# A change to a kernel

A Trainium2 kernel in raw Bass. Each change is traced through the code before it is run; then its result is given, and at the end why.

## The inputs

From the reference program:

~~~python
kernel_name = 'mk_pixart_resid_d2_seqx_r8_f3f431'
~~~

The reference program's inputs, by name, type and shape:

~~~text
x: float32 [4, 512, 128]
cond_1024: float32 [4, 128]
ctx_1024: float32 [4, 77, 128]
mask_BxS_bf0: bool [4, 512]
mask_BxS2_bf0: bool [4, 77]
L0_xcond_q_mu: float32 [1, 1, 128]
L0_xcond_q_logsig: float32 [1, 1, 128]
L0_xcond_lnkv_g: float32 [128]
L0_xcond_lnkv_b: float32 [128]
L0_xcond_lnq_g: float32 [128]
L0_xcond_lnq_b: float32 [128]
L0_xcond_lnm_g: float32 [128]
L0_xcond_lnm_b: float32 [128]
L0_xcond_lnp_g: float32 [128]
L0_xcond_lnp_b: float32 [128]
L0_xcond_wk: float32 [128, 128]
L0_xcond_bk: float32 [128]
L0_xcond_wv: float32 [128, 128]
L0_xcond_bv: float32 [128]
L0_xcond_wq: float32 [128, 128]
L0_xcond_bq: float32 [128]
L0_xcond_wu: float32 [128, 128]
L0_xcond_bu: float32 [128]
L0_xcond_w1: float32 [128, 128]
L0_xcond_b1: float32 [128]
L0_xcond_w2: float32 [128, 128]
L0_xcond_b2: float32 [128]
L0_ffn_w_g: float32 [128, 8]
L0_ffn_c_fc: float32 [8, 128, 512]
L0_ffn_c_proj: float32 [8, 512, 128]
L1_xcond_n1_w: float32 [6, 256, 128]
L1_xcond_n1_b: float32 [6, 256]
L1_xcond_n2_w: float32 [6, 256, 128]
L1_xcond_n2_b: float32 [6, 256]
L1_xcond_n3_w: float32 [6, 256, 128]
L1_xcond_n3_b: float32 [6, 256]
L1_xcond_qkv_w: float32 [6, 384, 128]
L1_xcond_so_w: float32 [6, 128, 128]
L1_xcond_cq_w: float32 [6, 128, 128]
L1_xcond_ck_w: float32 [6, 128, 128]
L1_xcond_cv_w: float32 [6, 128, 128]
L1_xcond_co_w: float32 [6, 128, 128]
L1_xcond_f1_w: float32 [6, 512, 128]
L1_xcond_f1_b: float32 [6, 512]
L1_xcond_f2_w: float32 [6, 128, 512]
L1_xcond_f2_b: float32 [6, 128]
L1_ffn_ln1_w: float32 [128]
L1_ffn_ln1_b: float32 [128]
L1_ffn_w1: float32 [512, 128]
L1_ffn_b1: float32 [512]
L1_ffn_ln2_w: float32 [512]
L1_ffn_ln2_b: float32 [512]
L1_ffn_w2: float32 [128, 512]
L1_ffn_b2: float32 [128]
~~~

## The kernel

This version passes the check below. Parts that the changes do not touch are left out, as marked.

~~~python
from contextlib import ExitStack, contextmanager
import numpy as np
import concourse.bass as bass
from concourse import mybir
ALU = mybir.AluOpType
ACT = mybir.ActivationFunctionType
AX = mybir.AxisListType
F32 = mybir.dt.float32
BF16 = mybir.dt.bfloat16
I32 = mybir.dt.int32
U8 = mybir.dt.uint8
P = 128
B, S, D = 4, 512, 128
TB = S // P
T = B * TB
N_CTX = 77
NC_ALL = B * N_CTX
SLOT_STEPS = 3
EXPERTS, HID, TOP_K = 8, 512, 2
# ... lines 20 to 22 left out
LAYERS, HEADS, HD = 6, 16, 8
PAIRS = HEADS // 2
GROUPS = HEADS // 4
UNITS = B * GROUPS
# ... lines 27 to 31 left out
ROWS_HEAD = HD * PRODUCTS
ROW_MASK = 2 * ROWS_HEAD
ROW_SHIFT = ROW_MASK + 1
ROWS_MAX = ROW_SHIFT
ROWS_ALL = ROW_SHIFT + 6
# ... lines 37 to 48 left out
class Chain:
    def __init__(self, engine, sem):
        self.engine, self.sem, self.n = engine, sem, 0
    def link(self, instruction):
        self.n += 1
        instruction.then_inc(self.sem, 1)
        self.engine.wait_ge(self.sem, self.n)
# ... lines 56 to 58 left out
        last = dve.bn_stats(st.bn[:n, t, :], rows[:, t, :])
    chain.link(last)
    for t in range(tiles):
        last = dve.bn_aggr(st.mv[:n, t, :], st.bn[:n, t, :])
# ... lines 63 to 67 left out
    for _ in range(3):
        chain.link(dve.tensor_tensor(a, r, r, ALU.mult))
        chain.link(dve.scalar_tensor_tensor(out=a, in0=a, scalar=-0.5, in1=var, op0=ALU.mult, op1=ALU.mult))
        chain.link(dve.scalar_tensor_tensor(out=r, in0=a, scalar=1.5, in1=r, op0=ALU.add, op1=ALU.mult))
# ... lines 72 to 79 left out
        def sem(name):
            sems.append(ctx.enter_context(nc.semaphore(name)))
            return sems[-1]
# ... lines 83 to 88 left out
    ident, ident0, lnx, lnc, ctx_ps, ctx_sb, kv_ps, kv_sb = (sem(n) for n in (
        "identity", "identity_zero", "noise_ready", "ctx_normal", "ctx_turned", "ctx_copied", "kv_ready", "kv_copied"))
    sig, dch, pch = sem("sigma"), sem("prep_dve"), sem("prep_pool")
# ... lines 92 to 212 left out
def slot_step(nc, a, m, sem):
    names = ("sl_dve", "sl_hat", "sl_turned", "sl_qin", "sl_q_ps", "sl_q", "sl_logits", "sl_max", "sl_p", "sl_attn",
             "sl_upd", "sl_new", "sl_biased")
    (dch, hat, turned, qin, q_ps, q_sb, logits, mx, probs, attn, upd, new, biased) = [sem(n) for n in names]
    scale = float(np.float32(1.0) / np.float32(D ** -0.5))
    with nc.Block() as block:
        @block.gpsimd
        def _(pool):
            pool.wait_ge(hat, B)
            nc.gpsimd.tensor_tensor(m.state[:], m.state[:], m.rows0[:, 4:5, :].to_broadcast([P, T, D]), ALU.add).then_inc(biased, 1)
# ... lines 223 to 243 left out
        def _(act):
            for b in range(B):
                act.wait_ge(turned, b + 1)
                nc.scalar.activation(m.xnT[:, b, :], m.ps[:, b % 2, :], ACT.Identity, bias=m.cols0[:, 3:4],
                                     scale=m.cols0[:, 2:3]).then_inc(qin, 1)
                act.wait_ge(q_ps, b + 1)
                nc.scalar.activation(m.qT[:, b, :], m.ps[:, 2 + b % 2, :], ACT.Identity, bias=m.cols0[:, 8:9]).then_inc(q_sb, 1)
                act.wait_ge(mx, b + 1)
                nc.scalar.activation(m.attn[0:N_CTX, b, :], m.ps[0:N_CTX, 4 + b % 2, :], ACT.Exp, bias=m.negmx[0:N_CTX, b:b + 1],
                                     scale=scale, accum_out=m.psum_rows[0:N_CTX, b:b + 1]).then_inc(probs, 1)
        @block.vector
        def _(dve):
# ... lines 256 to 270 left out
            for t in range(T):
                dve.wait_ge(upd, t + 1)
                bank = 6 + t % TB % 2
# ... lines 274 to 277 left out
    (dch, hat, turned, hin, h_ps, h_sb, out_ps, added, normal, gained) = [sem(n) for n in names]
    with nc.Block() as block:
# ... lines 280 to 294 left out
        def _(act):
            for b in range(B):
                act.wait_ge(turned, b + 1)
                nc.scalar.activation(m.xnT[:, b, :], m.ps[:, b % 2, :], ACT.Identity, bias=m.cols0[:, 5:6],
                                     scale=m.cols0[:, 4:5]).then_inc(hin, 1)
                act.wait_ge(h_ps, b + 1)
                nc.scalar.activation(m.qT[:, b, :], m.ps[:, 2 + b % 2, :], ACT.Gelu, bias=m.cols0[:, 9:10]).then_inc(h_sb, 1)
        @block.gpsimd
        def _(pool):
            pool.wait_ge(hat, B)
            for b in range(B):
                last = nc.gpsimd.tensor_tensor(m.state[:, b * TB:(b + 1) * TB, :], m.state[:, b * TB:(b + 1) * TB, :],
                                               m.cond_rows[:, b:b + 1, :].to_broadcast([P, TB, D]), ALU.add)
            last.then_inc(added, 1)
# ... lines 309 to 328 left out
def route_tokens(nc, a, m, sem):
    (dch, hat, turned, xt, logit, first, second, counted, wg_in, gate) = [sem(n) for n in (
        "rt_dve", "rt_hat", "rt_turned", "rt_xT", "rt_logits", "rt_first", "rt_second", "rt_counted", "rt_wg", "rt_gate")]
    expd = sem("rt_exp")
    by_e = [P, T, EXPERTS]
    with nc.Block() as block:
        @block.sync
        def _(sp):
            sp.dma_start(m.wg[:], a["w_g"]).then_inc(wg_in, 16)
            sp.wait_ge(wg_in, 16)
        @block.tensor
        def _(pe):
# ... lines 341 to 346 left out
            for b in range(B):
                pe.wait_ge(xt, b + 1)
                for t in range(TB):
                    at = (b * TB + t) * EXPERTS
# ... lines 351 to 357 left out
        def _(act):
            for b in range(B):
                act.wait_ge(turned, b + 1)
                nc.scalar.copy(m.xnT[:, b, :], m.ps[:, b, :]).then_inc(xt, 1)
            act.wait_ge(gate, 1)
            nc.scalar.activation(m.gate[:], m.gate[:], ACT.Exp).then_inc(expd, 1)
# ... lines 364 to 414 left out
def expert_pair(nc, a, m, sem, pair):
    (w_in, h_ps, h_sb, o_ps, o_sb, share) = [sem(n) for n in (
        "ex_weights", "ex_h_ready", "ex_h", "ex_out_ready", "ex_added", "ex_share")]
    steps = [(u, b) for u in range(2) for b in range(B)]
    with nc.Block() as block:
        @block.sync
        def _(sp):
            for u in range(2):
                sp.dma_start(m.fc[:, u], a["c_fc"][pair * 2 + u]).then_inc(w_in, 16)
                sp.dma_start(m.proj[:, u], a["c_proj"][pair * 2 + u]).then_inc(w_in, 16)
            sp.wait_ge(w_in, 64)
# ... lines 426 to 451 left out
        def _(act):
            for i in range(len(steps)):
                if i >= 2:
                    act.wait_ge(o_ps, i - 1)
                for c in range(CH):
                    act.wait_ge(h_ps, i * CH + c + 1)
                    nc.scalar.activation(m.hT[:, i % 2, c, :], m.ps[:, (i * CH + c) % 4, :], ACT.Gelu).then_inc(h_sb, 1)
        @block.vector
        def _(dve):
            nc.vector.tensor_copy(m.share2[:], m.share[:, bass.ts(pair, 2), :]).then_inc(share, 1)
            dve.wait_ge(share, 1)
            for i, (u, b) in enumerate(steps):
# ... lines 464 to 466 left out
                for t in range(TB):
                    at = b * TB + t
# ... lines 469 to 472 left out
def begin_layers(nc, a, m, sem):
    dch, start = sem("bl_dve"), sem("bl_start")
    with nc.Block() as block:
        @block.vector
        def _(dve):
            chain = Chain(dve, dch)
            chain.link(nc.vector.tensor_tensor(m.x[:], m.x[:], m.state[:], ALU.add))
            row_statistics(dve, chain, m.x[:], T, D, m.st)
            for t in range(T):
                last = normalise(dve, m.state[:], m.x[:], t, m.st)
            last.then_inc(start, 1)
def w_of(m, name):
    lo, hi = COLS[name]
    return m.w[:, lo:hi]
def project(nc, a, m, sem, layer, cross):
    tag = "c" if cross else "s"
    (w_in, w_rest, ada_ps, ada, dch, hat, turned, xn, q_ps, read, rot, hi, low, mid, lo, v_ps, v_sb) = [
        sem(f"{tag}p_{n}") for n in ("weights", "weights_rest", "ada_ready", "ada", "dve", "hat", "turned", "xn", "qk_ready", "qk_read",
                                     "rotated", "high", "less_high", "middle", "low", "v_ready", "v")]
# ... lines 492 to 500 left out
    with nc.Block() as block:
        @block.sync
        def _(sp):
# ... lines 504 to 508 left out
            for i, (name, _, b) in enumerate(rounds):
                parts = m.parts[:, i % 4, :, 0:width(i)]
# ... lines 511 to 526 left out
        def _(pe):
# ... lines 528 to 545 left out
            for i, (name, swapped, b) in enumerate(rounds):
                bank, n = 2 * (i % 2), width(i)
# ... lines 548 to 564 left out
        def _(act):
            if cross:
                act.wait_ge(v_ps, 1)
                nc.scalar.copy(m.vcaug[0:N_CTX, :, :, 0:HD],
                               m.ps[0:N_CTX, 4, :].rearrange("n (b h d) -> n b h d", b=B, d=HD)).then_inc(v_sb, 1)
            act.wait_ge(ada, 1)
            for b in range(B):
                act.wait_ge(turned, b + 1)
                nc.scalar.activation(m.xnT[:, b, :], m.ps[:, 5 + b % 2, :], ACT.Identity, bias=m.ada[:, B + b:B + b + 1],
                                     scale=m.ada[:, b:b + 1]).then_inc(xn, 1)
            for i in range(len(rounds) + 1):
                if i < len(rounds):
# ... lines 577 to 579 left out
                    nc.scalar.copy(m.parts[:, i % 4, 0, 0:width(i)], m.rot[:, i % 2, 0:width(i)]).then_inc(hi, 1)
                if i < len(rounds) and rounds[i][0] == "k":
                    b = rounds[i][2]
                    act.wait_ge(v_ps, b + 1)
                    nc.scalar.copy(m.vaug[:, b, :, :, 0:HD], m.ps[:, 4, :].rearrange("p (t h d) -> p t h d", t=TB, d=HD)).then_inc(v_sb, 1)
                if i >= 1:
                    act.wait_ge(low, i)
                    nc.scalar.copy(m.parts[:, (i - 1) % 4, 1, 0:width(i - 1)], m.left[:, (i - 1) % 2, 0:width(i - 1)]).then_inc(mid, 1)
        @block.gpsimd
        def _(pool):
            for i in range(len(rounds) + 1):
                if i < len(rounds):
                    pool.wait_ge(hi, i + 1)
                    if i >= 2:
                        pool.wait_ge(lo, i - 1)
                    nc.gpsimd.tensor_tensor(m.left[:, i % 2, 0:width(i)], m.rot[:, i % 2, 0:width(i)], m.parts[:, i % 4, 0, 0:width(i)],
                                            ALU.subtract).then_inc(low, 1)
                if i >= 1:
                    j = i - 1
                    pool.wait_ge(mid, i)
                    nc.gpsimd.tensor_tensor(m.parts[:, j % 4, 2, 0:width(j)], m.left[:, j % 2, 0:width(j)], m.parts[:, j % 4, 1, 0:width(j)],
                                            ALU.subtract).then_inc(lo, 1)
        @block.vector
        def _(dve):
            chain = Chain(dve, dch)
            row_statistics(dve, chain, m.state[:], T, D, m.st)
            for b in range(B):
# ... lines 607 to 609 left out
                if b == 0:
# ... lines 611 to 614 left out
                    nc.vector.tensor_scalar(m.ada[:, B:2 * B], m.ps[:, 7, B:2 * B], m.cols[:, 2 * n_at + 1:2 * n_at + 2], None,
                                            ALU.add).then_inc(ada, 1)
            for i, (_, _, b) in enumerate(rounds):
                bank, n = 2 * (i % 2), width(i)
                x, y, r, t = m.ps[:, bank, 0:n], m.ps[:, bank + 1, 0:n], m.rot[:, i % 2, 0:n], m.swap[:, i % 2, 0:n]
                cos, sin = m.cos[:], m.sin[:]
                if b is None:
                    x, y, r, t = (v.rearrange("p (b n) -> p b n", b=B) for v in (x, y, r, t))
                    cos, sin = (v[:, 0:N_CTX].unsqueeze(1).to_broadcast([P, B, N_CTX]) for v in (m.cos, m.sin))
                dve.wait_ge(q_ps, i + 1)
                if i >= 2:
                    dve.wait_ge(low, i - 1)
                nc.vector.tensor_tensor(r, x, cos, ALU.mult)
# ... lines 628 to 655 stand in the diff
            def load(b):
# ... lines 657 to 664 stand in the diff
                    sp.dma_start(dst, src[u]).then_inc(kq[b % 2], 16)
                sp.dma_start(m.k6[ROW_MASK:ROW_MASK + 1, b % 2],
                             a["neg_mask"][b:b + 1, :].unsqueeze(1).to_broadcast([1, HEADS, S])).then_inc(kq[b % 2], 16)
            load(0)
            load(1)
            for n in range(UNITS):
                sp.wait_ge(mt_sb, n + 1)
# ... lines 672 to 698 stand in the diff
                    pe.wait_ge(*reader[0])
                reader[0] = (next_reader, count)
            def turn_maxima(n):
                pe.wait_ge(maxima, n + 1)
                take_aux(mt_sb, n + 1)
                for t in range(TB):
# ... lines 705 to 734 stand in the diff
                take_aux(inverted, n + 1)
                for t in range(TB):
                    last = nc.tensor.matmul(m.ps[:, aux, 4 * t:4 * t + 4], m.unit[:, n % 2, t * P:(t + 1) * P], m.pick_sums[:],
# ... lines 738 to 744 stand in the diff
                                               m.ident[:])
                last.then_inc(spread, 1)
            def project_out(b):
                pe.wait_ge(on, GROUPS * (b + 1))
                take_aux(added, b + 1)
                for t in range(TB):
                    for g in range(GROUPS):
# ... lines 752 to 778 stand in the diff
                act.wait_ge(mt_ps, n + 1)
# ... lines 780 to 831 stand in the diff
                    dve.wait_ge(o_ps, n // GROUPS)
                nc.vector.tensor_tensor(m.on[:, n % GROUPS, :], m.unit[:, n % 2, :], m.ps[:, aux, :], ALU.mult).then_inc(on, 1)
            def add_to_state(b):
# ... lines 835 to 857 stand in the diff
        @block.sync
        def _(sp):
            src = a["ctx_keys"].rearrange("(i u r) c (b n) -> u b (r c) i n", u=2, r=HD, b=B)
            for b in range(B):
                for u in range(2):
                    dst = m.kc6[u * ROWS_HEAD:(u + 1) * ROWS_HEAD, b].rearrange("r (i u) n -> r u i n", u=2)[:, u]
                    sp.dma_start(dst, src[u, b]).then_inc(got, 16)
            sp.wait_ge(got, 16 * 2 * B)
def feed_forward(nc, a, m, sem):
    (ada_ps, ada, dch, hat, turned, xn, h_ps, h_sb, o_ps, biased, added) = [sem(f"ff_{n}") for n in (
        "ada_ready", "ada", "dve", "hat", "turned", "xn", "h_ready", "h", "out_ready", "biased", "added")]
    w1, w2 = w_of(m, "f1"), w_of(m, "f2")
    with nc.Block() as block:
        @block.tensor
        def _(pe):
# ... lines 873 to 883 left out
            def up(b):
                pe.wait_ge(xn, b + 1)
                for c in range(CH):
# ... lines 887 to 889 left out
                    nc.tensor.matmul(m.ps[:, n % 4, :], w1[:, c * P:(c + 1) * P], m.xnT[:, b, :], start=True, stop=True).then_inc(h_ps, 1)
            def down(b):
                pe.wait_ge(h_sb, (b + 1) * CH)
                if b >= 2:
                    pe.wait_ge(added, b - 1)
# ... lines 895 to 898 left out
                last.then_inc(o_ps, 1)
# ... lines 900 to 909 left out
        def _(act):
            act.wait_ge(ada, 1)
            def scale_shift(b):
                act.wait_ge(turned, b + 1)
                nc.scalar.activation(m.xnT[:, b, :], m.ps[:, 6 + b % 2, :], ACT.Identity, bias=m.ada[:, B + b:B + b + 1],
                                     scale=m.ada[:, b:b + 1]).then_inc(xn, 1)
# ... lines 916 to 927 left out
        def _(pool):
            pool.wait_ge(hat, B)
            nc.gpsimd.tensor_tensor(m.state[:], m.state[:], m.f2b[:].unsqueeze(1).to_broadcast([P, T, D]), ALU.add).then_inc(biased, 1)
# ... lines 931 to 946 left out
def quantised_block(nc, a, m, sem):
    (w_in, dch, wabs, wsum, wq, q1, q1_ps, q1T, h_ps, h_in, h_sb, q2, q2_ps, q2T, o_ps, done, out, rows_in, pch, gain) = [
        sem(f"qb_{n}") for n in ("weights", "dve", "abs", "abs_sum", "ternary", "q1", "q1_turned", "q1T", "h_ready", "h_in", "h",
                                 "q2", "q2_turned", "q2T", "out_ready", "done", "stored", "rows", "pool", "gain")]
    w_n = float(D * HID)
    hid = m.hid
    def quantise(dve, chain, rows, width, t0, t1, out_bf):
        big = m.absmax[:, t0:t1]
# ... lines 955 to 964 left out
    with nc.Block() as block:
        @block.sync
        def _(sp):
            sp.dma_start(m.tw[:, 0, :], a["ffn_w1"]).then_inc(w_in, 16)
            sp.dma_start(m.tw[:, 1, :], a["ffn_w2"]).then_inc(w_in, 16)
            sp.dma_start(m.frow[:], a["ffn_rows"].partition_broadcast(P)).then_inc(rows_in, 16)
            for b in range(B):
                sp.wait_ge(done, b + 1)
                sp.dma_start(a["out"][b].rearrange("(t p) d -> p t d", p=P), m.x[:, b * TB:(b + 1) * TB, :]).then_inc(out, 16)
            sp.wait_ge(out, 16 * B)
# ... lines 975 to 1031 left out
        def _(pool):
            chain = Chain(pool, pch)
            chain.link(nc.gpsimd.memset(m.ones32[:], 1.0))
        @block.vector
        def _(dve):
# ... lines 1037 to 1067 left out
            at = 2 * D
# ... lines 1069 to 1084 left out
            for n in range(T):
                b, t = n // TB, n % TB
                dve.wait_ge(o_ps, (b + 1) * TB)
# ... lines 1088 to 1091 left out
def build(nc, a):
    with ExitStack() as ctx:
        def sb(name, shape, dt=F32):
            return ctx.enter_context(nc.sbuf_tensor(name, shape, dt))
        big = sb("big", [P, T * HID])
        k6 = sb("k6", [P, 2, HEADS, S], BF16)
        w = sb("w", [P, W_COLS])
        vaug = sb("vaug", [P, B, TB, HEADS, 32])
# ... lines 1100 to 1104 left out
        m.ps = ctx.enter_context(nc.psum_tensor("ps", [P, 8, 512], F32))
        m.x = sb("x", [P, T, D])
        m.state = sb("state", [P, T, D])
        m.hat = sb("hat", [P, T, D])
        m.xnT = sb("xnT", [P, B, S])
        m.ident = sb("ident", [P, P])
        m.ident_bf = sb("ident_bf", [P, P], BF16)
# ... lines 1112 to 1128 left out
        m.sin = sb("sin", [P, S])
        m.mask_u8 = sb("mask_u8", [B, S], U8)
        m.cmask_u8 = sb("cmask_u8", [B, N_CTX], U8)
        m.negmask = sb("negmask", [B, S], BF16)
        m.negcmask = sb("negcmask", [B, N_CTX], BF16)
        m.shift_rows = big[0:6, 0:HEADS * S // 2].bitcast(BF16).rearrange("r (h n) -> r h n", h=HEADS)
# ... lines 1135 to 1141 stand in the diff
        m.slot_v = early(3100, B, D + 1)
        m.qT = big[:, 0:B * S].rearrange("p (b n) -> p b n", b=B)
        m.attn = big[:, B * S:2 * B * S].rearrange("p (b n) -> p b n", b=B)
        m.rowmx = sb("rowmx", [P, B])
        m.negmx = sb("negmx", [P, B])
        m.psum_rows = sb("psum_rows", [P, B])
# ... lines 1148 to 1158 left out
        m.total = sb("total", [P, EXPERTS])
# ... lines 1160 to 1168 left out
        m.k6 = k6
        m.kc6 = sb("kc6", [P, B, HEADS, N_CTX], BF16)
        m.q6 = sb("q6", [P, 2, PAIRS, S], BF16)
        m.vaug = vaug
        m.vcaug = sb("vcaug", [P, B, HEADS, 32])
        m.rot = big[:, 0:2 * S].rearrange("p (i n) -> p i n", i=2)
# ... lines 1175 to 1185 stand in the diff
        m.tw = w[:, 0:2 * HID].rearrange("p (i n) -> p i n", i=2)
        m.tern = sb("tern", [P, 2, HID], BF16)
        m.frow = w[:, 2 * HID:5 * HID + 3 * D]
        m.wabs = sb("wabs", [P, 2])
        m.wmean = sb("wmean", [P, 2])
        m.wscale = sb("wscale", [P, 2])
# ... lines 1192 to 1202 left out
        with stage(nc) as sem:
            route_tokens(nc, a, m, sem)
        with nc.Fori(0, EXPERTS // 2) as pair, stage(nc) as sem:
            expert_pair(nc, a, m, sem, pair)
        with stage(nc) as sem:
# ... lines 1208 to 1217 stand in the diff
def rotary_tables():
    half = HD // 2
    inv = np.float32(1.0) / np.power(np.float32(10000.0), np.arange(half, dtype=np.float32) / np.float32(half))
    ang = np.arange(S, dtype=np.float32)[:, None] * inv
    cos, sin = np.cos(ang).T.astype(np.float32), np.sin(ang).T.astype(np.float32)
    return np.tile(np.concatenate([cos, cos]), (HEADS, 1)), np.tile(np.concatenate([-sin, sin]), (HEADS, 1))
# ... lines 1224 to 1270 left out
~~~

## The check

Each version is built for the chip and then run in the instruction-level simulator with its race detector on. The run must end, and the outputs must be finite and agree with the reference within bounds. A version can fail by a data race, a semaphore race, a deadlock, NaN or inf, wrong values, a read of memory that it has not written, or a refusal by the build. The simulator fills memory that was never written with NaN and refuses most reads of bytes that still belong to an earlier tile.

## Change 1, to the kernel above

~~~diff
--- before.py
+++ after.py
@@ -628,28 +628,19 @@
                 nc.vector.tensor_tensor(t, y, sin, ALU.mult).then_inc(read, 1)
                 dve.wait_ge(read, i + 1)
                 nc.vector.tensor_tensor(r, r, t, ALU.add).then_inc(rot, 1)
-def attend(nc, a, m, sem, cross):
-    tag = "c" if cross else "s"
-    (kq0, kq1, s_ready, s_read, maxima, mt_ps, mt_sb, m_rows, st_ready, probs, pv, sums_ready, inverted, u_sb, spread, on, o_ps, added, dch) = [
-        sem(f"{tag}a_{n}") for n in ("stacked0", "stacked1", "max_scores", "max_read", "maxima", "shift_turned", "shift_copied",
-                                     "shift_rows", "scores", "probs", "weighted", "sums", "sums_inverted", "unit_copied",
-                                     "inverse_spread", "unit_done", "projected", "added", "dve")]
+def attend(nc, a, m, sem):
+    (kq0, kq1, s_ready, s_read, maxima, mt_ps, mt_sb, m_rows, st_ready, probs, pv, sums_ready, inverted, widened, u_sb, spread, on,
+     o_ps, added, dch) = [sem(f"sa_{n}") for n in (
+        "stacked0", "stacked1", "max_scores", "max_read", "maxima", "shift_turned", "shift_copied", "shift_rows", "scores", "probs",
+        "weighted", "sums", "sums_inverted", "inverse_widened", "unit_copied", "inverse_spread", "unit_done", "projected", "added", "dve")]
     kq = (kq0, kq1)
-    keys = N_CTX if cross else S
-    kts = 1 if cross else TB
-    kw = N_CTX if cross else P
-    steps = 2 * kts
-    pieces = TB if cross else 4 * TB
-    per_step = pieces // steps
-    loads = 1 if cross else 4
-    wo = w_of(m, "co" if cross else "so")
+    wo = w_of(m, "so")
     scale = float(np.float32(1.0) / np.float32(np.sqrt(HD)))
-    st_bank, s_bank, pv_bank, aux = 0, 4, 6, 7
+    st_bank, s_bank, pv_bank, aux = 0, 3, 6, 7
+    steps = 4 * TB
     total = UNITS * steps
-    def k_of(b, h, lo, n):
-        return m.kc6[:, b, h, lo:lo + n] if cross else m.k6[:, b % 2, h, lo:lo + n]
-    def v_of(b, kt, h):
-        return m.vcaug[0:kw, b, h, :] if cross else m.vaug[:, b, kt, h, :]
+    ahead = 28
+    turn_at, gather_at, spread_at, project_at = 6, 9, 12, 15
     with nc.Block() as block:
         @block.sync
         def _(sp):
@@ -657,8 +648,6 @@
                 if b >= 2:
                     sp.wait_ge(st_ready, (b - 1) * GROUPS * steps)
                 sp.dma_start(m.q6[0:ROW_MASK, b % 2], a["queries"][b].rearrange("(i r) c n -> (r c) i n", i=PAIRS)).then_inc(kq[b % 2], 16)
-                if cross:
-                    return
                 src = a["keys"][b].rearrange("(i u r) c n -> u (r c) i n", u=2, r=HD)
                 for u in range(2):
                     dst = m.k6[u * ROWS_HEAD:(u + 1) * ROWS_HEAD, b % 2].rearrange("r (i u) n -> r u i n", u=2)[:, u]
@@ -672,27 +661,19 @@
                 b, g = n // GROUPS, n % GROUPS
                 for i in range(2):
                     sp.dma_start(m.q6[ROW_SHIFT:ROWS_ALL, b % 2, 2 * g + i, :], m.mt[6 * i:6 * i + 6, n % 2, :]).then_inc(m_rows, 16)
-                if g == GROUPS - 1 and b + 2 < B:
-                    load(b + 2)
+                if g == 0 and 1 <= b < B - 1:
+                    load(b + 1)
         @block.tensor
         def _(pe):
-            def max_scores(n, piece):
+            def max_scores(at):
+                n, qt, h = at // steps, at % steps // 4, at % 4
                 b, g = n // GROUPS, n % GROUPS
-                at = n * pieces + piece
-                if n % GROUPS == 0 and piece == 0:
-                    pe.wait_ge(kq[b % 2], 16 * loads * (b // 2 + 1))
-                if at >= 2:
-                    pe.wait_ge(s_read, at - 1)
-                if cross:
-                    for h in range(4):
-                        last = nc.tensor.matmul(m.ps[:, s_bank + at % 2, h * N_CTX:(h + 1) * N_CTX],
-                                                m.q6[0:ROWS_MAX, b % 2, 2 * g + h // 2, piece * P:(piece + 1) * P],
-                                                k_of(b, 4 * g + h, 0, keys)[0:ROWS_MAX], start=True, stop=True)
-                else:
-                    qt, h = piece // 4, piece % 4
-                    last = nc.tensor.matmul(m.ps[:, s_bank + at % 2, :], m.q6[0:ROWS_MAX, b % 2, 2 * g + h // 2, qt * P:(qt + 1) * P],
-                                            k_of(b, 4 * g + h, 0, keys)[0:ROWS_MAX], start=True, stop=True)
-                last.then_inc(s_ready, 1)
+                if at % (GROUPS * steps) == 0:
+                    pe.wait_ge(kq[b % 2], 64 * (b // 2 + 1))
+                if at >= 3:
+                    pe.wait_ge(s_read, at - 2)
+                nc.tensor.matmul(m.ps[:, s_bank + at % 3, :], m.q6[0:ROWS_MAX, b % 2, 2 * g + h // 2, qt * P:(qt + 1) * P],
+                                 m.k6[0:ROWS_MAX, b % 2, 4 * g + h, :], start=True, stop=True).then_inc(s_ready, 1)
             reader = [None]
             def take_aux(next_reader, count):
                 if reader[0] is not None:
@@ -705,30 +686,24 @@
                     last = nc.tensor.transpose(m.ps[0:12, aux, :].bitcast(BF16)[:, t * P:(t + 1) * P],
                                                m.mparts[:, n % 2, t, :, :].rearrange("p h c -> p (h c)"), m.ident_bf[:])
                 last.then_inc(mt_ps, 1)
-            def shifted_scores(gs):
-                n, s = gs // steps, gs % steps
+            def shifted_scores(at):
+                n, kt, j = at // steps, at % steps // 4, at % 4
                 b, g = n // GROUPS, n % GROUPS
-                kt, i = s // 2, s % 2
-                if s == 0:
+                if at % steps == 0:
                     pe.wait_ge(m_rows, 32 * (n + 1))
-                if gs >= 2:
-                    pe.wait_ge(probs, gs - 1)
-                for u in range(2):
-                    last = nc.tensor.matmul(m.ps[0:kw, st_bank + 2 * (gs % 2) + u, :],
-                                            k_of(b, 4 * g + 2 * i + u, kt * kw, kw)[0:ROWS_ALL],
-                                            m.q6[0:ROWS_ALL, b % 2, 2 * g + i, :], start=True, stop=True)
-                last.then_inc(st_ready, 1)
-            def weigh_values(gs):
-                n, s = gs // steps, gs % steps
+                if at >= 3:
+                    pe.wait_ge(probs, at - 2)
+                nc.tensor.matmul(m.ps[:, st_bank + at % 3, :], m.k6[0:ROWS_ALL, b % 2, 4 * g + j, kt * P:(kt + 1) * P],
+                                 m.q6[0:ROWS_ALL, b % 2, 2 * g + j // 2, :], start=True, stop=True).then_inc(st_ready, 1)
+            def weigh_values(quad):
+                n, kt = quad // TB, quad % TB
                 b, g = n // GROUPS, n % GROUPS
-                kt, i = s // 2, s % 2
-                pe.wait_ge(probs, gs + 1)
-                if s == 0 and n >= 1:
+                pe.wait_ge(probs, 4 * (quad + 1))
+                if kt == 0 and n >= 1:
                     pe.wait_ge(u_sb, n)
-                for u in range(2):
-                    j = 2 * i + u
-                    last = nc.tensor.matmul(m.ps[32 * j:32 * j + 32, pv_bank, :], v_of(b, kt, 4 * g + j), m.probs[0:kw, gs % 4, u, :],
-                                            start=(kt == 0), stop=(kt == kts - 1))
+                for j in range(4):
+                    last = nc.tensor.matmul(m.ps[32 * j:32 * j + 32, pv_bank, :], m.vaug[:, b, kt, 4 * g + j, :], m.probs[:, quad % 2, j, :],
+                                            start=(kt == 0), stop=(kt == TB - 1))
                 last.then_inc(pv, 1)
             def gather_sums(n):
                 pe.wait_ge(u_sb, n + 1)
@@ -738,7 +713,7 @@
                                             start=True, stop=True)
                 last.then_inc(sums_ready, 1)
             def spread_inverse(n):
-                pe.wait_ge(inverted, n + 1)
+                pe.wait_ge(widened, n + 1)
                 take_aux(on, n + 1)
                 for t in range(TB):
                     last = nc.tensor.transpose(m.ps[:, aux, t * P:(t + 1) * P], m.inverse[:, n % 2, t, :, :].rearrange("p h r -> p (h r)"),
@@ -752,27 +727,26 @@
                         last = nc.tensor.matmul(m.ps[:, aux, t * P:(t + 1) * P], m.on[:, g, t * P:(t + 1) * P], wo[:, g * D:(g + 1) * D],
                                                 start=(g == 0), stop=(g == GROUPS - 1))
                 last.then_inc(o_ps, 1)
-            for n in range(2):
-                for piece in range(pieces):
-                    max_scores(n, piece)
-            turn_maxima(0)
-            for gs in range(total + 4):
-                n, s = gs // steps, gs % steps
-                if gs < total:
-                    shifted_scores(gs)
-                    if n + 2 < UNITS:
-                        for piece in range(s * per_step, (s + 1) * per_step):
-                            max_scores(n + 2, piece)
-                if 1 <= gs <= total:
-                    weigh_values(gs - 1)
-                if gs < total and s == 0 and n + 1 < UNITS:
+            for at in range(ahead):
+                max_scores(at)
+                if at == steps + turn_at:
+                    turn_maxima(0)
+            for at in range(total + steps):
+                n, s = at // steps, at % steps
+                if at < total:
+                    shifted_scores(at)
+                if at + ahead < total:
+                    max_scores(at + ahead)
+                if s % 4 == 3 and 0 <= at // 4 - 1 < total // 4:
+                    weigh_values(at // 4 - 1)
+                if s == turn_at and n + 1 < UNITS:
                     turn_maxima(n + 1)
-                if gs >= steps + 1 and (gs - 1) % steps == 0 and (gs - 1) // steps <= UNITS:
-                    gather_sums((gs - 1) // steps - 1)
-                if gs >= steps + 2 and (gs - 2) % steps == 0 and (gs - 2) // steps <= UNITS:
-                    spread_inverse((gs - 2) // steps - 1)
-                if gs >= 4 * steps + 3 and (gs - 3) % (4 * steps) == 0:
-                    project_out((gs - 3) // (4 * steps) - 1)
+                if s == gather_at and n >= 1:
+                    gather_sums(n - 1)
+                if s == spread_at and n >= 1:
+                    spread_inverse(n - 1)
+                if s == project_at and n >= 1 and n % GROUPS == 0:
+                    project_out(n // GROUPS - 1)
         @block.scalar
         def _(act):
             def copy_maxima(n):
@@ -780,52 +754,53 @@
                 if n >= 2:
                     act.wait_ge(m_rows, 32 * (n - 1))
                 nc.scalar.copy(m.mt[0:12, n % 2, :], m.ps[0:12, aux, :].bitcast(BF16)[:, 0:S]).then_inc(mt_sb, 1)
+            def copy_unit(n):
+                act.wait_ge(pv, TB * (n + 1))
+                if n >= 2:
+                    act.wait_ge(on, n - 1)
+                nc.scalar.copy(m.unit[:, n % 2, :], m.ps[:, pv_bank, :]).then_inc(u_sb, 1)
             copy_maxima(0)
-            for gs in range(total):
-                n, s = gs // steps, gs % steps
-                act.wait_ge(st_ready, gs + 1)
-                if gs >= 4:
-                    act.wait_ge(pv, gs - 3)
-                nc.scalar.activation(m.probs[0:kw, gs % 4], m.ps[0:kw, st_bank + 2 * (gs % 2):st_bank + 2 * (gs % 2) + 2, :],
-                                     ACT.Exp, scale=scale).then_inc(probs, 1)
-                if s == 0:
-                    if n >= 1:
-                        act.wait_ge(pv, gs)
-                        if n >= 3:
-                            act.wait_ge(on, n - 2)
-                        nc.scalar.copy(m.unit[:, (n - 1) % 2, :], m.ps[:, pv_bank, :]).then_inc(u_sb, 1)
-                    if n + 1 < UNITS:
-                        copy_maxima(n + 1)
-            act.wait_ge(pv, total)
-            act.wait_ge(on, UNITS - 2)
-            nc.scalar.copy(m.unit[:, (UNITS - 1) % 2, :], m.ps[:, pv_bank, :]).then_inc(u_sb, 1)
+            for at in range(total):
+                n, s = at // steps, at % steps
+                act.wait_ge(st_ready, at + 1)
+                if s % 4 == 0 and at >= 8:
+                    act.wait_ge(pv, at // 4 - 1)
+                nc.scalar.activation(m.probs[:, at // 4 % 2, at % 4, :], m.ps[:, st_bank + at % 3, :], ACT.Exp, scale=scale).then_inc(probs, 1)
+                if s == 4 and n >= 1:
+                    copy_unit(n - 1)
+                if s == turn_at + 1 and n + 1 < UNITS:
+                    copy_maxima(n + 1)
+            copy_unit(UNITS - 1)
+        @block.gpsimd
+        def _(pool):
+            for n in range(UNITS):
+                pool.wait_ge(inverted, n + 1)
+                if n >= 2:
+                    pool.wait_ge(spread, n - 1)
+                nc.gpsimd.tensor_copy(m.inverse[:, n % 2].rearrange("p t h r -> p (t h) r"),
+                                      m.invsum[:, 0:4 * TB].unsqueeze(2).to_broadcast([P, 4 * TB, 32])).then_inc(widened, 1)
         @block.vector
         def _(dve):
             chain = Chain(dve, dch)
-            def row_maxima(n, piece):
-                at = n * pieces + piece
+            def row_maxima(at):
                 dve.wait_ge(s_ready, at + 1)
-                if cross:
-                    nc.vector.tensor_reduce(m.maxima[:, piece, :], m.ps[:, s_bank + at % 2, 0:4 * N_CTX].rearrange("p (h n) -> p h n", h=4),
-                                            AX.X, ALU.max).then_inc(s_read, 1)
-                else:
-                    qt, h = piece // 4, piece % 4
-                    nc.vector.reduce_max(m.maxima[:, qt, h:h + 1], m.ps[:, s_bank + at % 2, :], AX.X).then_inc(s_read, 1)
+                qt, h = at % steps // 4, at % 4
+                nc.vector.reduce_max(m.maxima[:, qt, h:h + 1], m.ps[:, s_bank + at % 3, :], AX.X).then_inc(s_read, 1)
             def split_maxima(n):
-                dve.wait_ge(s_read, (n + 1) * pieces)
+                dve.wait_ge(s_read, (n + 1) * steps)
                 if n >= 2:
                     dve.wait_ge(mt_ps, n - 1)
                 parts = m.mparts[:, n % 2]
-                chain.link(nc.vector.tensor_copy(parts[:, :, :, 0], m.maxima[:]))
-                chain.link(nc.vector.tensor_tensor(m.maxima[:], m.maxima[:], parts[:, :, :, 0], ALU.subtract))
-                chain.link(nc.vector.tensor_copy(parts[:, :, :, 1], m.maxima[:]))
-                nc.vector.tensor_tensor(parts[:, :, :, 2], m.maxima[:], parts[:, :, :, 1], ALU.subtract).then_inc(maxima, 1)
+                chain.link(nc.vector.tensor_copy(parts[:, :, :, 0], m.maxima[:, :, 0:4]))
+                chain.link(nc.vector.tensor_tensor(m.maxima[:, :, 0:4], m.maxima[:, :, 0:4], parts[:, :, :, 0], ALU.subtract))
+                chain.link(nc.vector.tensor_copy(parts[:, :, :, 1], m.maxima[:, :, 0:4]))
+                nc.vector.tensor_tensor(parts[:, :, :, 2], m.maxima[:, :, 0:4], parts[:, :, :, 1], ALU.subtract).then_inc(maxima, 1)
                 dve.wait_ge(maxima, n + 1)
             def invert_sums(n):
                 dve.wait_ge(sums_ready, n + 1)
-                chain.link(nc.vector.reciprocal(m.invsum[:], m.ps[:, aux, 0:4 * TB]))
-                nc.vector.tensor_copy(m.inverse[:, n % 2].rearrange("p t h r -> p (t h) r"),
-                                      m.invsum[:].unsqueeze(2).to_broadcast([P, 4 * TB, 32])).then_inc(inverted, 1)
+                if n >= 1:
+                    dve.wait_ge(widened, n)
+                nc.vector.reciprocal(m.invsum[:, 0:4 * TB], m.ps[:, aux, 0:4 * TB]).then_inc(inverted, 1)
             def divide_unit(n):
                 dve.wait_ge(spread, n + 1)
                 if n % GROUPS == 0 and n >= GROUPS:
@@ -835,23 +810,224 @@
                 dve.wait_ge(o_ps, b + 1)
                 nc.vector.tensor_tensor(m.state[:, b * TB:(b + 1) * TB, :], m.state[:, b * TB:(b + 1) * TB, :],
                                         m.ps[:, aux, :].rearrange("p (t d) -> p t d", t=TB), ALU.add).then_inc(added, 1)
-            for n in range(2):
-                for piece in range(pieces):
-                    row_maxima(n, piece)
-                split_maxima(n)
-            for gs in range(total + 4):
-                n, s = gs // steps, gs % steps
-                if n + 2 < UNITS:
-                    for piece in range(s * per_step, (s + 1) * per_step):
-                        row_maxima(n + 2, piece)
-                    if s == steps - 1:
-                        split_maxima(n + 2)
-                if gs >= steps + 1 and (gs - 1) % steps == 0 and (gs - 1) // steps <= UNITS:
-                    invert_sums((gs - 1) // steps - 1)
-                if gs >= steps + 2 and (gs - 2) % steps == 0 and (gs - 2) // steps <= UNITS:
-                    divide_unit((gs - 2) // steps - 1)
-                if gs >= 4 * steps + 3 and (gs - 3) % (4 * steps) == 0:
-                    add_to_state((gs - 3) // (4 * steps) - 1)
+            def reduce_scores(at):
+                row_maxima(at)
+                if at % steps == steps - 1:
+                    split_maxima(at // steps)
+            for at in range(ahead):
+                reduce_scores(at)
+            for at in range(total + steps):
+                n, s = at // steps, at % steps
+                if at + ahead < total:
+                    reduce_scores(at + ahead)
+                if s == gather_at and n >= 1:
+                    invert_sums(n - 1)
+                if s == spread_at and n >= 1:
+                    divide_unit(n - 1)
+                if s == project_at and n >= 1 and n % GROUPS == 0:
+                    add_to_state(n // GROUPS - 1)
+def attend_context(nc, a, m, sem):
+    (kq0, kq1, s_ready, s_read, maxima, mt_ps, mt_sb, m_rows, st_ready, probs, pv, sums_ready, inverted, widened, u_sb, spread, on,
+     o_ps, added, dch, kq2, row_ones) = [sem(f"ca_{n}") for n in (
+        "stacked0", "stacked1", "max_scores", "max_read", "maxima", "shift_turned", "shift_copied", "shift_rows", "scores", "probs",
+        "weighted", "sums", "sums_inverted", "inverse_widened", "unit_copied", "inverse_spread", "unit_done", "projected", "added", "dve",
+        "stacked2", "mask_row")]
+    kq = (kq0, kq1, kq2)
+    q6 = (m.q6[:, 0], m.q6[:, 1], m.q6_third)
+    wo = w_of(m, "co")
+    scale = float(np.float32(1.0) / np.float32(np.sqrt(HD)))
+    st_bank, s_bank, pv_bank, aux0, aux1 = 0, 3, 5, 6, 7
+    steps = HEADS
+    total = B * steps
+    ahead = 26
+    turn_at, gather_at, spread_at, project_at = 8, 5, (7, 9, 11, 13), 15
+    def aux_of(g):
+        return (aux0, aux1)[g % 2]
+    with nc.Block() as block:
+        @block.sync
+        def _(sp):
+            def load(b):
+                if b >= 3:
+                    sp.wait_ge(st_ready, (b - 2) * steps)
+                sp.dma_start(q6[b % 3][0:ROW_MASK], a["queries"][b].rearrange("(i r) c n -> (r c) i n", i=PAIRS)).then_inc(kq[b % 3], 16)
+            for b in range(3):
+                load(b)
+            for b in range(B):
+                sp.wait_ge(mt_sb, b + 1)
+                for i in range(PAIRS):
+                    sp.dma_start(q6[b % 3][ROW_SHIFT:ROWS_ALL, i, :], m.mct[6 * i:6 * i + 6, b % 2, :]).then_inc(m_rows, 16)
+                if b == 1:
+                    load(3)
+        @block.tensor
+        def _(pe):
+            def max_scores(at):
+                b, qt, g = at // steps, at % steps // GROUPS, at % GROUPS
+                if at % steps == 0:
+                    pe.wait_ge(kq[b % 3], 16 * (b // 3 + 1))
+                if at == 2 * steps:
+                    pe.wait_ge(row_ones, 1)
+                if at >= 2:
+                    pe.wait_ge(s_read, at - 1)
+                for h in range(4):
+                    last = nc.tensor.matmul(m.ps[:, s_bank + at % 2, h * N_CTX:(h + 1) * N_CTX],
+                                            q6[b % 3][0:ROWS_MAX, 2 * g + h // 2, qt * P:(qt + 1) * P],
+                                            m.kc6[0:ROWS_MAX, b, 4 * g + h, :], start=True, stop=True)
+                last.then_inc(s_ready, 1)
+            reader = {}
+            def take_aux(bank, next_reader, count):
+                if bank in reader:
+                    pe.wait_ge(*reader[bank])
+                reader[bank] = (next_reader, count)
+            def turn_maxima(b):
+                pe.wait_ge(maxima, b + 1)
+                take_aux(aux1, mt_sb, b + 1)
+                for t in range(TB):
+                    last = nc.tensor.transpose(m.ps[0:3 * HEADS, aux1, :].bitcast(BF16)[:, t * P:(t + 1) * P],
+                                               m.mcparts[:, t, :, :].rearrange("p h c -> p (h c)"), m.ident_bf[:])
+                last.then_inc(mt_ps, 1)
+            def shifted_scores(at):
+                b, h = at // steps, at % steps
+                if h == 0:
+                    pe.wait_ge(m_rows, 16 * PAIRS * (b + 1))
+                if at >= 3:
+                    pe.wait_ge(probs, at - 2)
+                nc.tensor.matmul(m.ps[0:N_CTX, st_bank + at % 3, :], m.kc6[0:ROWS_ALL, b, h, :], q6[b % 3][0:ROWS_ALL, h // 2, :],
+                                 start=True, stop=True).then_inc(st_ready, 1)
+            def weigh_values(quad):
+                b, g = quad // GROUPS, quad % GROUPS
+                pe.wait_ge(probs, 4 * (quad + 1))
+                if quad >= 1:
+                    pe.wait_ge(u_sb, quad)
+                for j in range(4):
+                    last = nc.tensor.matmul(m.ps[32 * j:32 * j + 32, pv_bank, :], m.vcaug[0:N_CTX, b, 4 * g + j, :],
+                                            m.cprobs[quad % 2][0:N_CTX, j, :], start=True, stop=True)
+                last.then_inc(pv, 1)
+            def gather_sums(b):
+                pe.wait_ge(u_sb, GROUPS * (b + 1))
+                take_aux(aux0, inverted, b + 1)
+                for g in range(GROUPS):
+                    for t in range(TB):
+                        at = 4 * (TB * g + t)
+                        last = nc.tensor.matmul(m.ps[:, aux0, at:at + 4], m.units[:, b % 2, g, t * P:(t + 1) * P], m.pick_sums[:],
+                                                start=True, stop=True)
+                last.then_inc(sums_ready, 1)
+            def spread_inverse(b, g):
+                pe.wait_ge(widened, GROUPS * b + g + 1)
+                take_aux(aux_of(g), on, GROUPS * b + g + 1)
+                for t in range(TB):
+                    last = nc.tensor.transpose(m.ps[:, aux_of(g), t * P:(t + 1) * P],
+                                               m.inverses[:, g, 4 * t:4 * t + 4, :].rearrange("p h r -> p (h r)"), m.ident[:])
+                last.then_inc(spread, 1)
+            def project_out(b):
+                pe.wait_ge(on, GROUPS * (b + 1))
+                take_aux(aux1, added, b + 1)
+                for t in range(TB):
+                    for g in range(GROUPS):
+                        last = nc.tensor.matmul(m.ps[:, aux1, t * P:(t + 1) * P], m.units[:, b % 2, g, t * P:(t + 1) * P],
+                                                wo[:, g * D:(g + 1) * D], start=(g == 0), stop=(g == GROUPS - 1))
+                last.then_inc(o_ps, 1)
+            for at in range(ahead):
+                max_scores(at)
+                if at == steps + turn_at:
+                    turn_maxima(0)
+            for at in range(total + steps):
+                b, s = at // steps, at % steps
+                if at < total:
+                    shifted_scores(at)
+                if at % 4 == 1 and 4 < at < total + 4:
+                    weigh_values(at // 4 - 1)
+                if at + ahead < total:
+                    max_scores(at + ahead)
+                if s == gather_at and b >= 1:
+                    gather_sums(b - 1)
+                if s == turn_at and b + 1 < B:
+                    turn_maxima(b + 1)
+                if s in spread_at and b >= 1:
+                    spread_inverse(b - 1, spread_at.index(s))
+                if s == project_at and b >= 1:
+                    project_out(b - 1)
+        @block.scalar
+        def _(act):
+            def copy_maxima(b):
+                act.wait_ge(mt_ps, b + 1)
+                if b >= 2:
+                    act.wait_ge(m_rows, 16 * PAIRS * (b - 1))
+                nc.scalar.copy(m.mct[:, b % 2, :], m.ps[0:3 * HEADS, aux1, :].bitcast(BF16)[:, 0:S]).then_inc(mt_sb, 1)
+            def copy_unit(quad):
+                b, g = quad // GROUPS, quad % GROUPS
+                act.wait_ge(pv, quad + 1)
+                if g == 0 and b >= 2:
+                    act.wait_ge(o_ps, b - 1)
+                nc.scalar.copy(m.units[:, b % 2, g, :], m.ps[:, pv_bank, :]).then_inc(u_sb, 1)
+            copy_maxima(0)
+            for at in range(total):
+                b, s = at // steps, at % steps
+                act.wait_ge(st_ready, at + 1)
+                if at % 4 == 0 and at >= 8:
+                    act.wait_ge(pv, at // 4 - 1)
+                nc.scalar.activation(m.cprobs[at // 4 % 2][0:N_CTX, at % 4, :], m.ps[0:N_CTX, st_bank + at % 3, :], ACT.Exp,
+                                     scale=scale).then_inc(probs, 1)
+                if at % 4 == 2 and at >= 4:
+                    copy_unit(at // 4 - 1)
+                if s == turn_at + 1 and b + 1 < B:
+                    copy_maxima(b + 1)
+            copy_unit(total // 4 - 1)
+        @block.gpsimd
+        def _(pool):
+            pool.memset(m.q6_third[ROW_MASK:ROW_MASK + 1], 1.0).then_inc(row_ones, 1)
+            for b in range(B):
+                pool.wait_ge(inverted, b + 1)
+                if b >= 1:
+                    pool.wait_ge(spread, GROUPS * b)
+                for g in range(GROUPS):
+                    nc.gpsimd.tensor_copy(m.inverses[:, g], m.invsum[:, g * 4 * TB:(g + 1) * 4 * TB].unsqueeze(2)
+                                          .to_broadcast([P, 4 * TB, 32])).then_inc(widened, 1)
+        @block.vector
+        def _(dve):
+            chain = Chain(dve, dch)
+            def row_maxima(at):
+                dve.wait_ge(s_ready, at + 1)
+                qt, g = at % steps // GROUPS, at % GROUPS
+                nc.vector.tensor_reduce(m.maxima[:, qt, 4 * g:4 * g + 4],
+                                        m.ps[:, s_bank + at % 2, 0:4 * N_CTX].rearrange("p (h n) -> p h n", h=4),
+                                        AX.X, ALU.max).then_inc(s_read, 1)
+            def split_maxima(b):
+                dve.wait_ge(s_read, (b + 1) * steps)
+                if b >= 1:
+                    dve.wait_ge(mt_ps, b)
+                chain.link(nc.vector.tensor_copy(m.mcparts[:, :, :, 0], m.maxima[:]))
+                chain.link(nc.vector.tensor_tensor(m.maxima[:], m.maxima[:], m.mcparts[:, :, :, 0], ALU.subtract))
+                chain.link(nc.vector.tensor_copy(m.mcparts[:, :, :, 1], m.maxima[:]))
+                nc.vector.tensor_tensor(m.mcparts[:, :, :, 2], m.maxima[:], m.mcparts[:, :, :, 1], ALU.subtract).then_inc(maxima, 1)
+                dve.wait_ge(maxima, b + 1)
+            def invert_sums(b):
+                dve.wait_ge(sums_ready, b + 1)
+                if b >= 1:
+                    dve.wait_ge(widened, GROUPS * b)
+                nc.vector.reciprocal(m.invsum[:], m.ps[:, aux0, 0:4 * TB * GROUPS]).then_inc(inverted, 1)
+            def divide_group(b, g):
+                dve.wait_ge(spread, GROUPS * b + g + 1)
+                nc.vector.tensor_tensor(m.units[:, b % 2, g, :], m.units[:, b % 2, g, :], m.ps[:, aux_of(g), :], ALU.mult).then_inc(on, 1)
+            def add_to_state(b):
+                dve.wait_ge(o_ps, b + 1)
+                nc.vector.tensor_tensor(m.state[:, b * TB:(b + 1) * TB, :], m.state[:, b * TB:(b + 1) * TB, :],
+                                        m.ps[:, aux1, :].rearrange("p (t d) -> p t d", t=TB), ALU.add).then_inc(added, 1)
+            def reduce_scores(at):
+                row_maxima(at)
+                if at % steps == steps - 1:
+                    split_maxima(at // steps)
+            for at in range(ahead):
+                reduce_scores(at)
+            for at in range(total + steps):
+                b, s = at // steps, at % steps
+                if at + ahead < total:
+                    reduce_scores(at + ahead)
+                if s == gather_at and b >= 1:
+                    invert_sums(b - 1)
+                if s in spread_at and b >= 1:
+                    divide_group(b - 1, spread_at.index(s))
+                if s == project_at and b >= 1:
+                    add_to_state(b - 1)
 def stack_context_keys(nc, a, m, sem):
     got = sem("ctx_stacked")
     with nc.Block() as block:
@@ -1135,7 +1311,7 @@
         m.tri = sb("tri", [P, P], BF16)
         m.ones = sb("ones", [P, P], BF16)
         m.pick_sums = sb("pick_sums", [P, 4])
-        m.invsum = sb("invsum", [P, 4 * TB])
+        m.invsum = sb("invsum", [P, 4 * TB * GROUPS])
         m.prefer = sb("prefer", [P, EXPERTS])
         m.slot_k = early(2400, NC_ALL)
         m.slot_vT = early(2750, NC_ALL)
@@ -1175,11 +1351,17 @@
         m.left = big[:, 4 * S:6 * S].rearrange("p (i n) -> p i n", i=2)
         m.swap = big[:, 8 * S:10 * S].rearrange("p (i n) -> p i n", i=2)
         m.parts = big[:, 10 * S:16 * S].bitcast(BF16).rearrange("p (i c n) -> p i c n", i=4, c=3)
-        m.probs = big[:, 0:8 * S].rearrange("p (i u n) -> p i u n", i=4, u=2)
+        m.probs = big[:, 0:8 * S].rearrange("p (i u n) -> p i u n", i=2, u=4)
         m.unit = big[:, 8 * S:10 * S].rearrange("p (i n) -> p i n", i=2)
         m.inverse = big[:, 10 * S:12 * S].rearrange("p (i t h r) -> p i t h r", i=2, t=TB, h=4)
         m.on = big[:, 12 * S:16 * S].rearrange("p (g n) -> p g n", g=GROUPS)
-        m.maxima = sb("maxima", [P, TB, 4])
+        m.units = big[:, 0:8 * S].rearrange("p (i g n) -> p i g n", i=2, g=GROUPS)
+        m.inverses = big[:, 8 * S:12 * S].rearrange("p (g t r) -> p g t r", g=GROUPS, r=32)
+        m.q6_third = big[:, 12 * S:16 * S].bitcast(BF16).rearrange("p (i n) -> p i n", i=PAIRS)
+        m.cprobs = (m.xnT, m.hat[:].rearrange("p t d -> p (t d)").rearrange("p (j n) -> p j n", j=4))
+        m.maxima = sb("maxima", [P, TB, HEADS])
+        m.mcparts = sb("mcparts", [P, TB, HEADS, 3], BF16)
+        m.mct = sb("mct", [3 * HEADS, 2, S], BF16)
         m.mparts = sb("mparts", [P, 2, TB, 4, 3], BF16)
         m.mt = sb("mt", [12, 2, S], BF16)
         m.hid = big[:].rearrange("p (t n) -> p t n", t=T)
@@ -1208,10 +1390,10 @@
             begin_layers(nc, a, m, sem)
         with nc.Fori(0, LAYERS) as layer, stage(nc) as sem:
             project(nc, a, m, sem, layer, False)
-            attend(nc, a, m, sem, False)
+            attend(nc, a, m, sem)
             project(nc, a, m, sem, layer, True)
             stack_context_keys(nc, a, m, sem)
-            attend(nc, a, m, sem, True)
+            attend_context(nc, a, m, sem)
             feed_forward(nc, a, m, sem)
         with stage(nc) as sem:
             quantised_block(nc, a, m, sem)
~~~

### Trace

1. Hunks in order.
- `attend` loses `cross`, gains `widened`; banks are st 0-2, s 3-5, pv 6, aux 7; `steps`=16, `total`=256, `ahead`=28.
- Sync: the cross return goes; `load(b + 1)` moves to g==0.
- PE: `max_scores`, `shifted_scores`, `weigh_values`, `spread_inverse` and the main loop are rewritten.
- ScalarE: one exp per bank, plus `copy_unit`.
- GpSimd: new widening of `m.invsum` into `m.inverse`.
- VectorE: `maxima[:, :, 0:4]`, reciprocal only.
- New `attend_context`: st 0-2, s 3-4, pv 5, aux 6 and 7, third query buffer, `units`, `inverses`, `mcparts`, `mct`, `cprobs`.
- `invsum` becomes 64 wide, `maxima` [P,4,16]; new views of `big`; the layer loop calls both functions.

2. Self loads. Does the wait value match? Each load is one query, two key and one mask DMA, 64 in all; PE waits `64 * (b // 2 + 1)` at at = 0, 64, 128, 192. `load(2)` is issued at n=4 after `st_ready` ≥ 64, so every read of buffer 0 for b=0 is complete, the max scores having been issued still earlier; the PSUM page states that matmuls complete in program order. `max_scores(128)` runs at iteration 100, well after 63. `load(3)` comes at n=8 with `st_ready` ≥ 128, needed at iteration 164. Unit 8's shift DMAs precede that wait, so the wait does not starve iteration 128.

3. Self PSUM rotation. Score at=3 reuses bank 0 after `probs` ≥ 1; max score 3 reuses bank 3 after `s_read` ≥ 1. Both name the reader of at-3. At at=255 the values are 253. No bank belongs to two roles.

4. Self probabilities. Quad q writes slot q%2; at=8 waits `pv` ≥ 1, the weighing of quad 0. PE issues quad q at iteration 4q+7, after `probs` ≥ 4(q+1). Could the `u_sb` wait cycle? Quad 4n is weighed at iteration 16n+7 and needs `copy_unit(n-1)`, which ScalarE runs after exp 16n+4. That needs `pv` ≥ 4n, given by quad 4n-1 at PE iteration 16n+3. PE reaches 16n+7 with exp count 16n+5, which ScalarE has before its copy. No cycle. Last quad 63 falls at iteration 259, inside 272.

5. Self maxima. Split n+1 ends at index 16n+31, iteration 16n+3, and `turn_maxima(n+1)` is at 16n+6. Prologue: split 0 at index 15, turn 0 after index 22. `mparts` slot n%2 waits `mt_ps` ≥ n-1. Unit 0's copy opens ScalarE's stream, so iteration 0 gets its rows. The `m_rows` batches do not mix: unit n+1's DMAs follow the turn at 16n+6, after PE passed `32 * (n + 1)`.

6. Self auxiliary bank. Order in unit n: turn (6), gather (9), spread (12), project (15), each `take_aux` waiting on the previous reader: `mt_sb`, `inverted`, `on`, `added`. At iteration 16n+9 the wait is `mt_sb` ≥ n+2, which ScalarE gives after exp 16n+7, already fed. VectorE runs reduce before invert and PE issues the max score before gather, so their orders agree. GpSimd waits `inverted` n+1 and `spread` n-1; VectorE waits `widened` n before rewriting `invsum`. All are SBUF operands, legal for GpSimd. The removed chain link guarded reciprocal against the broadcast copy, now guarded by `inverted`. `m.on` slot 0 waits `o_ps` n//4; `unit` waits `on` ≥ n-1. The final n=16 does gather, spread and project_out(3).

7. Context queries: can b=3 overwrite b=0 early? `load(3)` waits `st_ready` ≥ 16, the end of b=0, and is called at b=1 after that batch's eight shift DMAs. PE needs those DMAs at iteration 16 and `kq0` ≥ 32 at iteration 22. The b=3 shift rows also follow that wait. `m_rows` has 128 per batch; DMAs of b+1 come after the turn at s=8, once PE has passed 128(b+1). `mct` slot b%2 waits 128(b-1), correct.

8. Third buffer: who writes every row read? 0:ROW_MASK by DMA, ROW_MASK by the GpSimd memset, ROW_SHIFT:ROWS_ALL by the shift DMAs. PE waits `kq[2]` and `row_ones` at at=32. Size 4S fp32 is 4096 bf16, 8 x 512. It lies at 12S:16S, clear of `units` 0:8S and `inverses` 8S:12S. PRODUCTS is in left-out lines, so the memset's start partition cannot be computed here.

9. Context maxima. Index at gives qt=at%16//4, g=at%4, heads 4g..4g+3, matching `maxima[:, qt, 4 * g:4 * g + 4]`. Four 77-column matmuls use 308 of 512 columns, each a complete group. Split b waits `mt_ps` ≥ b before rewriting single-buffered `mcparts`; split 1 is at iteration 5, turn 0 in the prologue at index 24. Transposed row 3h+c agrees with `mct[6i:6i+6]`, heads 2i and 2i+1.

10. Context weighing. Quad q is weighed at 4q+5, copied after exp 4q+6, and quad q+1 at 4q+9 waits `u_sb` q+1; PE there only needs `probs` 4q+7, so it proceeds. The last, quad 15, falls at iteration 65; ScalarE's trailing copy waits `pv` ≥ 16. `cprobs` reuse waits `pv` ≥ q-1. `xnT` and `hat` are each 2048 fp32 and no printed line in this block touches them otherwise; feed_forward's prints show `xnT` written anew, while its `hat` lines are left out.

11. Context tail for batch b-1: gather at s=5 waits `u_sb` 4b, given after exp 16b+2. Bank 6 then goes gather, g0 (7), g2 (11), with readers `inverted`, `on`, `on`. Bank 7 goes turn (8), g1 (9), g3 (13), project (15). Does g1 deadlock on `mt_sb`? ScalarE copies after exp 16b+9, whose score PE issued earlier in the same iteration; it proceeds. Columns 4(4g+t) match `inverses[:, g, 4t:4t+4]`. GpSimd waits `spread` ≥ 4b; VectorE waits `widened` ≥ 4b. Division in place follows `spread`, hence after gather on PE. `copy_unit` at g=0, b=2 waits `o_ps` ≥ 1, protecting the projection's reads. In the tail b=4 bank 7's reader is `added` 3, already due from s=15 of b=3.

12. Space. Growth is 192 B each for `maxima` and `invsum`, 384 B for `mcparts`, 2048 B for `mct`, under 3 KiB; the total cannot be formed. The loop stage grows by four semaphores. Vector operands never include two PSUM tensors.

13. Weighing. No printed access lacks an ordering and no wait cycle appears. The riskiest new access is the reuse of query buffer 0 for b=3, closed by `sp.wait_ge(st_ready, (b - 2) * steps)`; next is `hat`/`xnT` as probability storage, resting partly on unseen lines. The forecast is a pass.

Verdict before the run: it passes the check (chance of passing: 85 in 100).

### Result

The version passed the check.

## Why change 1 passed

A near version deadlocked:

~~~text
DeadlockException: Deadlock detected!
simulate(): machine quiescent with 26 timeline(s) still parked — deadlock:
  core 0 I-5755: parked on SemWait { wait: SyncWait { sync_type: semaphore, id: 233, ant_name: Some("ca_shift_copied"), wait_mode: sem_ge_imm, wait_value: Some(2), wait_reg: None }, receive_overhead_ns: 0 }
  core 0 I-5961: parked on SemWait { wait: SyncWait { sync_type: semaphore, id: 227, ant_name: Some("ca_stacked0"), wait_mode: sem_ge_imm, wait_value: Some(32), wait_reg: None }, receive_overhead_ns: 12 }
[cut]
~~~

From that version to this one (the hunks that bear on the fault; 2 others are left out):

~~~diff
--- before.py
+++ after.py
@@ -829,8 +829,10 @@
 def attend_context(nc, a, m, sem):
     (kq0, kq1, s_ready, s_read, maxima, mt_ps, mt_sb, m_rows, st_ready, probs, pv, sums_ready, inverted, widened, u_sb, spread, on,
-     o_ps, added, dch) = [sem(f"ca_{n}") for n in (
+     o_ps, added, dch, kq2, row_ones) = [sem(f"ca_{n}") for n in (
         "stacked0", "stacked1", "max_scores", "max_read", "maxima", "shift_turned", "shift_copied", "shift_rows", "scores", "probs",
-        "weighted", "sums", "sums_inverted", "inverse_widened", "unit_copied", "inverse_spread", "unit_done", "projected", "added", "dve")]
-    kq = (kq0, kq1)
+        "weighted", "sums", "sums_inverted", "inverse_widened", "unit_copied", "inverse_spread", "unit_done", "projected", "added", "dve",
+        "stacked2", "mask_row")]
+    kq = (kq0, kq1, kq2)
+    q6 = (m.q6[:, 0], m.q6[:, 1], m.q6_third)
     wo = w_of(m, "co")
     scale = float(np.float32(1.0) / np.float32(np.sqrt(HD)))
@@ -838,6 +840,6 @@
     steps = HEADS
     total = B * steps
-    ahead = 28
-    turn_at, gather_at, spread_at, project_at = 6, 5, (7, 9, 11, 13), 15
+    ahead = 26
+    turn_at, gather_at, spread_at, project_at = 8, 5, (7, 9, 11, 13), 15
     def aux_of(g):
         return (aux0, aux1)[g % 2]
@@ -846,15 +848,15 @@
         def _(sp):
             def load(b):
-                if b >= 2:
-                    sp.wait_ge(st_ready, (b - 1) * steps)
-                sp.dma_start(m.q6[0:ROW_MASK, b % 2], a["queries"][b].rearrange("(i r) c n -> (r c) i n", i=PAIRS)).then_inc(kq[b % 2], 16)
-            load(0)
-            load(1)
+                if b >= 3:
+                    sp.wait_ge(st_ready, (b - 2) * steps)
+                sp.dma_start(q6[b % 3][0:ROW_MASK], a["queries"][b].rearrange("(i r) c n -> (r c) i n", i=PAIRS)).then_inc(kq[b % 3], 16)
+            for b in range(3):
+                load(b)
             for b in range(B):
                 sp.wait_ge(mt_sb, b + 1)
                 for i in range(PAIRS):
-                    sp.dma_start(m.q6[ROW_SHIFT:ROWS_ALL, b % 2, i, :], m.mct[6 * i:6 * i + 6, b % 2, :]).then_inc(m_rows, 16)
-                if 1 <= b < B - 1:
-                    load(b + 1)
+                    sp.dma_start(q6[b % 3][ROW_SHIFT:ROWS_ALL, i, :], m.mct[6 * i:6 * i + 6, b % 2, :]).then_inc(m_rows, 16)
+                if b == 1:
+                    load(3)
         @block.tensor
         def _(pe):
@@ -862,10 +864,12 @@
                 b, qt, g = at // steps, at % steps // GROUPS, at % GROUPS
                 if at % steps == 0:
-                    pe.wait_ge(kq[b % 2], 16 * (b // 2 + 1))
+                    pe.wait_ge(kq[b % 3], 16 * (b // 3 + 1))
+                if at == 2 * steps:
+                    pe.wait_ge(row_ones, 1)
                 if at >= 2:
                     pe.wait_ge(s_read, at - 1)
                 for h in range(4):
                     last = nc.tensor.matmul(m.ps[:, s_bank + at % 2, h * N_CTX:(h + 1) * N_CTX],
-                                            m.q6[0:ROWS_MAX, b % 2, 2 * g + h // 2, qt * P:(qt + 1) * P],
+                                            q6[b % 3][0:ROWS_MAX, 2 * g + h // 2, qt * P:(qt + 1) * P],
                                             m.kc6[0:ROWS_MAX, b, 4 * g + h, :], start=True, stop=True)
                 last.then_inc(s_ready, 1)
@@ -1353,4 +1358,5 @@
         m.units = big[:, 0:8 * S].rearrange("p (i g n) -> p i g n", i=2, g=GROUPS)
         m.inverses = big[:, 8 * S:12 * S].rearrange("p (g t r) -> p g t r", g=GROUPS, r=32)
+        m.q6_third = big[:, 12 * S:16 * S].bitcast(BF16).rearrange("p (i n) -> p i n", i=PAIRS)
         m.cprobs = (m.xnT, m.hat[:].rearrange("p t d -> p (t d)").rearrange("p (j n) -> p j n", j=4))
         m.maxima = sb("maxima", [P, TB, HEADS])
~~~

The easiest place to break is the query load for b=2 in `attend_context`, because PE computes max scores ahead of the shift turns. Index 32 is the first of b=2. With `ahead = 26`, `max_scores(32)` runs at iteration 6, before `turn_maxima(1)` at iteration 8. `for b in range(3): load(b)` keeps it right: `load(2)` has no wait, since `q6[b % 3]` gives it `m.q6_third`. Only `load(3)` waits. It needs `mt_sb` 2 (turn at iteration 8) and `st_ready` 16 (score 15), and PE first needs it at iteration 22.

The near version had two buffers and `load(b + 1)` behind `sp.wait_ge(mt_sb, b + 1)` with b=1. With `ahead = 28`, `max_scores(32)` came at iteration 4 and waited for `kq0` ≥ 32. The turn for b=1 stood at iteration 6, behind it on the same queue. The message shows both sides: a wait for "ca_shift_copied" 2 (likely the sync queue) and one for "ca_stacked0" 32 (likely PE). Moving the turn alone would not help: `load(2)` also needed `st_ready` 16, hence PE iteration 15 (not run). The deciding rule comes from the code: a wait on one queue must not need a later instruction of that queue.

On a chip. No chip run of this version is shown, and a pass in the simulator leaves that open.

The trace in hindsight. The forecast was right. Step 7 decided most of it, placing `load(3)` before iteration 22. The trace never places `max_scores(32)` at iteration 6 against the turn at 8; step 8 only says "PE waits `kq[2]`", without noting that `load(2)` waits for nothing. Step 10 is false in "PE there only needs `probs` 4q+7": weighing quad q+1 also waits for `probs` ≥ 4q+8; its exp follows the copy on ScalarE and its score is already issued, so no cycle arises. The pass settles, for the simulator, step 8's memset start partition and steps 10 and 13's doubt about `hat` and `xnT`, which rested on left-out lines; step 12's total also stayed unformed.

To carry over. When a change makes PE run further ahead into a later batch, find the iteration of the first use of each load and check that every wait before that load is met by PE work issued earlier; count the buffers by how long the oldest one is still read.
